# A change to a kernel

A Trainium2 kernel in raw Bass. Each change is traced through the code before it is run; then its result is given, and at the end why.

## The inputs

From the reference program:

~~~python
kernel_name = 'mk_gps_d1_gnn_r8_1a441d'
~~~

The reference program's inputs, by name, type and shape:

~~~text
x: float32 [6250, 256]
src: int32 [100000]
dst: int32 [100000]
L0_gnn_weight: float32 [256, 256]
L0_gnn_attn_l: float32 [4, 64]
L0_gnn_attn_r: float32 [4, 64]
L0_mix_w_qkv: float32 [1536, 256]
L0_mix_w_out: float32 [256, 512]
L0_mix_b_out: float32 [256]
L0_ffn_router_w1: float32 [256, 128]
L0_ffn_router_b1: float32 [128]
L0_ffn_router_w2: float32 [128, 6]
L0_ffn_router_b2: float32 [6]
L0_ffn_expert_w1: float32 [6, 256, 256]
L0_ffn_expert_b1: float32 [6, 256]
L0_ffn_expert_w2: float32 [6, 256, 256]
L0_ffn_expert_b2: float32 [6, 256]
L0_ffn_expert_w3: float32 [6, 256, 256]
L0_ffn_expert_b3: float32 [6, 256]
~~~

## The kernel

This version passes the check below. Parts that the changes do not touch are left out, as marked.

~~~python
import concourse.bass as bass
from concourse import mybir
from contextlib import ExitStack
FP32 = mybir.dt.float32
FP32R = mybir.dt.float32r
I32 = mybir.dt.int32
ALU = mybir.AluOpType
ACT = mybir.ActivationFunctionType
AX = mybir.AxisListType
N, D = 6250, 256
GH, GC = 4, 64
MH, MC = 8, 64
MI = MH * MC
E, F, RH = 6, 256, 128
EPS = 1e-5
P = 125
# ... lines 17 to 19 left out
KC = D // 128
AHEAD = 7
HALF = G // 2
Q = 10
GROUPS = T // Q
H = Q // 2
IN_G = 16 * 2 * H
# ... lines 27 to 53 stand in the diff
    with ctx:
        def sb(name, shape, dt=FP32):
            return ctx.enter_context(nc.sbuf_tensor(name, shape, dt))
        def sem(name):
            return ctx.enter_context(nc.semaphore(name))
        xt_tab = nc.dram_tensor("xt_tab", (N, XTW), FP32, kind="Internal").ap()
        al_tab = nc.dram_tensor("al_tab", (N, GH), FP32, kind="Internal").ap()
        tab0 = nc.dram_tensor("tab0", (E * REG + S, ROW), FP32, kind="Internal").ap()
        tab1 = nc.dram_tensor("tab1", (E * REG + S, ROW1), FP32, kind="Internal").ap()
        ident = sb("ident", [128, 128])
# ... lines 64 to 68 left out
        wkv_h, wkv_l = sb("wkv_h", [128, KC, 2 * MI], FP32R), sb("wkv_l", [128, KC, 2 * MI], FP32R)
        wg_h, wg_l = sb("wg_h", [128, KC, GW], FP32R), sb("wg_l", [128, KC, GW], FP32R)
        wq_sb = sb("wq_sb", [128, MI // 128, D])
        woT_sb = sb("woT_sb", [128, MI // 128, D])
        mix_w = sb("mix_w", [128, KC, D])
        rw1_sb = sb("rw1_sb", [128, KC, RH])
        rb1_sb = sb("rb1_sb", [RH, 1])
# ... lines 76 to 94 stand in the diff
        rs = sb("rs", [P, G])
        nmr = sb("nmr", [P, G])
        rs_all, nmr_all = sb("rs_all", [P, T + G]), sb("nmr_all", [P, T + G])
        work = sb("work", [128, 6 * MI])
        kv_raw = arena[:, 0:KC * 2 * MI].rearrange("p (c n) -> p c n", c=KC)
        g_at = KC * 2 * MI
# ... lines 101 to 125 left out
        idx_s, idx_d = sb("idx_s", [P, 2, H], I32), sb("idx_d", [P, 2, H], I32)
        lg = sb("lg", [P, 4, Q, EP])
        oh = sb("oh", [P, Q, 2, EP], FP32R)
        rk = sb("rk", [P, Q, 2, EP])
        tw = sb("tw", [P, 8, Q])
        posf = sb("posf", [P, Q, 2])
# ... lines 132 to 138 stand in the diff
        ntl = sb("ntl", [1, 2, EP])
        free = xring[:, :, :].rearrange("p g n -> p (g n)")
        ge_at = 2 * EP * NM
        gn_at = ge_at + 2 * NTT * E
        ncmp = free[0:1, 0:ge_at].rearrange("p (k e m) -> p k e m", k=2, e=EP)
        ends = sb("ends", [1, 2, EP])
        jj = sb("jj", [1, NTT])
        ge = free[0:1, ge_at:gn_at].rearrange("p (k j e) -> p k j e", k=2, j=NTT)
# ... lines 147 to 159 stand in the diff
        d_ps = ctx.enter_context(nc.psum_tensor("d_ps", [128, 512], FP32))
        def half_t(bank):
            return bank[:, 0:KC * 128].rearrange("p (c n) -> p c n", c=KC)
        ma_ps = [kv_ps[0][:, 0:512], kv_ps[0][:, 512:1024]]
# ... lines 164 to 171 stand in the diff
        centred, kvh_done = sem("centred"), sem("kvh_done")
        split_h, split_l = sem("split_h"), sem("split_l")
        bs_done, ag_done, sd_done, fin_done = sem("bs_done"), sem("ag_done"), sem("sd_done"), sem("fin_done")
        xn_ready, pt_ready, xh_ready, xl_ready = sem("xn_ready"), sem("pt_ready"), sem("xh_ready"), sem("xl_ready")
        k_ready, v_ready, xt_ready = sem("k_ready"), sem("v_ready"), sem("xt_ready")
        sqk_done, sqv_done, red_done, sse_done = sem("sqk_done"), sem("sqv_done"), sem("red_done"), sem("sse_done")
        pr_done, sr_done, rc_done = sem("pr_done"), sem("sr_done"), sem("rc_done")
        ks_ready, xts_done, dots_done = sem("ks_ready"), sem("xts_done"), sem("dots_done")
        xt_out = [sem(f"xt_out{h}") for h in range(2)]
        dT_done, a_done, as_done, m_done, mw_done = (sem("dT_done"), sem("a_done"), sem("as_done"),
                                                     sem("m_done"), sem("mw_done"))
        idx_done = sem("idx_done")
        g_in = [sem(f"g_in{b}") for b in range(2)]
        al_step, al_ready, ex_done = sem("al_step"), sem("al_ready"), sem("ex_done")
        xn1_done, t1_done, xT1_done, ma_done = sem("xn1_done"), sem("t1_done"), sem("xT1_done"), sem("ma_done")
        gp_done, gt_done, y2_done, x2_done = sem("gp_done"), sem("gt_done"), sem("y2_done"), sem("x2_done")
        bs2_done, ag2_done, sd2_done, fin2_done = sem("bs2_done"), sem("ag2_done"), sem("sd2_done"), sem("fin2_done")
        xn2_done, t2_done, xT2_done = sem("xn2_done"), sem("t2_done"), sem("xT2_done")
        rh_done, rhT_done, lg_done = sem("rh_done"), sem("rhT_done"), sem("lg_done")
        step_done, lgx_ready, ex2_done, d_ready, ex3_done = (sem("step_done"), sem("lgx_ready"), sem("ex2_done"),
                                                        sem("d_ready"), sem("ex3_done"))
        oh_ready, rk_done, row_ready = sem("oh_ready"), sem("rk_done"), sem("row_ready")
        sc_out = [sem(f"sc_out{g}") for g in range(Q)]
# ... lines 195 to 203 stand in the diff
        al_t = al_tab.rearrange("(p t) n -> p t n", t=T)
        W1, W2, RAW = 16 * 4, 16 * 12, 16 * 3
        def groups(engine, step):
            step(0, None, 0)
            with engine.Fori(0, GROUPS // 2) as it:
                step(it * 2 + 1, it * 2, 1)
                step(it * 2 + 2, it * 2 + 1, 0)
# ... lines 211 to 221 stand in the diff
            def chunks(w):
                return w.rearrange("(c p) n -> p c n", p=128)
            ev = [w.rearrange("e (c p) n -> e p c n", p=128) for w in (ew1, ew2, ew3)]
            def expert(at):
                for layer in range(3):
                    wide = weight_in[:, layer * LW:(layer + 1) * LW].rearrange("p (c n) -> p c n", c=KC)
                    sp.dma_start(wide, ev[layer][at, :, :, :].rearrange("a p c n -> (a p) c n")).then_inc(raw_in, 16)
            for g in range(G):
                if g == 2:
                    sp.dma_start(kv_raw, chunks(w_kv)).then_inc(w1_in, 16)
                    sp.dma_start(wg_raw[:, :, 0:D], chunks(w_g)).then_inc(w1_in, 16)
                    for s, a in enumerate((a_r, a_l)):
                        sp.dma_start(att_bc[:, s, :], a.rearrange("h c -> (h c)").partition_broadcast(128)).then_inc(w1_in, 16)
                sp.dma_start(xring[:, g, :], x_t[:, g, :]).then_inc(x_in[g], 16)
            expert(slice(0, 1))
            sp.dma_start(src_all[:, :], src[0:N].rearrange("(p t) -> p t", t=T)).then_inc(w2_in, 16)
            sp.dma_start(dst_all[:, :], dst[0:N].rearrange("(p t) -> p t", t=T)).then_inc(w2_in, 16)
            sp.dma_start(wq_sb[:, :, :], chunks(w_q)).then_inc(w2_in, 16)
            sp.dma_start(woT_sb[:, :, :], chunks(w_oT)).then_inc(w2_in, 16)
            sp.dma_start(bo_sb, b_out.partition_broadcast(33)).then_inc(w2_in, 16)
            sp.dma_start(rw1_sb[:, :, :], chunks(rw1)).then_inc(w2_in, 16)
# ... lines 243 to 251 stand in the diff
                    sp.dma_start(xring[:, g, :], x_t[:, at(g), :].rearrange("p a n -> p (a n)")).then_inc(x_in[g], 16)
                    if g == 3:
                        sp.wait_ge(split_l, it + 1)
# ... lines 255 to 258 left out
            def store(it, h):
                lo = HALF * h
                sp.wait_ge(xts_done, it * G + (1 + lo + HALF))
                sp.dma_start(xt_t[:, bass.ds(it * G + lo, HALF), :], xts[:, lo:lo + HALF, 0:XTW]).then_inc(xt_out[h], 16)
# ... lines 263 to 277 left out
            def fill_up(k):
                tab = (tab0, tab1)[k]
                rows = skip_rows[:, ROW1 - tab.shape[1]:ROW1]
                if k == 1:
                    sp.dma_start(tab[E * REG:E * REG + S, :], rows).then_inc(fill_out[k], 16)
                sp.load(end_regs, fill[0:1, k, 0:E])
                for reg in end_regs:
                    end = sp.snap(reg, min_val=0, max_val=(E - 1) * REG + N)
                    sp.dma_start(tab[bass.ds(end, S), :], rows).then_inc(fill_out[k], 16)
            fill_up(0)
            sp.wait_ge(tab_done, 1)
# ... lines 289 to 318 stand in the diff
                pool.memset(buf[:, :, :, :].bitcast(FP32), 0.0).then_inc(x_zero, 1)
            pool.memset(ident[:, :], 0.0).then_inc(pool_c, 1)
            pool.memset(tri[:, :].bitcast(FP32), 0.0).then_inc(pool_c, 1)
# ... lines 322 to 339 left out
            part = -(-S // Q)
            pool.wait_ge(pool_c, 12)
            for g in range(Q):
                lo, hi = g * part, min(g * part + part, S)
                pool.dma_start(tab0[E * REG + lo:E * REG + hi, :], skip_rows[lo:hi, D:ROW1]).then_inc(sc_out[g], 16)
            def wait_alone(semaphore, value):
                value = pool.to_reg(value)
                pool.wait_ge(pool_c, 1)
                pool.wait_ge(semaphore, value)
# ... lines 349 to 354 left out
            def gathers(n, b, at, turn):
# ... lines 356 to 362 left out
                for g in range(H):
                    pool.indirect_dma_start(out=alg[:, b, g, :], out_offset=None, in_=al_tab,
                                            in_offset=bass.IndirectOffsetOnAxis(ap=idx_s[:, b, g:g + 1], axis=0)
                                            ).then_inc(g_in[b], 16)
                    pool.indirect_dma_start(out=xtg[:, b, g, :], out_offset=None, in_=xt_tab,
                                            in_offset=bass.IndirectOffsetOnAxis(ap=idx_d[:, b, g:g + 1], axis=0)
# ... lines 369 to 376 left out
            pool.wait_ge(w2_in, W2)
            for b in range(2):
                gathers(b, b, slice(b * H, b * H + H), None)
            with pool.Fori(0, 2) as it:
                for b in range(2):
                    gathers(it * 2 + (2 + b), b, bass.ds(it * Q + (2 + b) * H, H), it)
            for n in range(GROUPS):
                scatters(n, n % 2)
                if n + 3 < GROUPS:
# ... lines 386 to 407 stand in the diff
            def stdev(h, value):
                lo = HALF * h
                act.wait_ge(ag_done, value)
                act.activation(sd[:, lo:lo + HALF], mv[:, lo:lo + HALF, 1], ACT.Sqrt, bias=eps_sb[0:P, 0:1]).then_inc(sd_done, 1)
            def upper(b):
                act.activation(x_h[:, b, :, 0:P], half_t(pt[b])[:, :, 0:P], ACT.Copy).then_inc(xh_ready, 1)
# ... lines 414 to 416 left out
            act.wait_ge(prep, PREP_EPS)
# ... lines 418 to 447 left out
            act.activation(a_sb, kv_ps[0][:, :].rearrange("p (b n) -> p b n", b=MI // 128), ACT.Copy,
                           scale=1.0 / N).then_inc(as_done, 1)
            act.wait_ge(m_done, 1)
            act.activation(mix_w[:, :, :], pt[0][:, :].rearrange("p (c n) -> p c n", c=KC), ACT.Copy).then_inc(mw_done, 1)
            def normal1(a, g):
# ... lines 453 to 456 left out
                act.activation(xn[:, g % 2, :], xring[:, j, :], ACT.Identity, bias=nmr_all[:, bass.ds(n, 1)],
                               scale=rs_all[:, bass.ds(n, 1)]).then_inc(xn1_done, 1)
# ... lines 459 to 465 left out
            def step(a, b, p):
                def softmax(h):
                    act.wait_ge(al_ready, a * 2 + (h + 1))
                    act.activation(al[:, 2, :, :], al[:, 1, :, :], ACT.Exp).then_inc(ex_done, 1)
                if b is not None:
                    act.wait_ge(ag2_done, b * Q + Q)
                    act.activation(sd[:, :], mv[:, :, 1], ACT.Sqrt, bias=eps_sb[0:P, 0:1]).then_inc(sd2_done, 1)
                if a is not None:
                    softmax(0)
                def normal2(g):
                    if g >= 2:
                        act.wait_ge(t2_done, b * Q + (g - 1))
                    act.activation(xnr[:, g % 2, :], xr[1 - p][:, g, 0:D], ACT.Identity,
                                   bias=xr[1 - p][:, g, C_NMR:C_NMR + 1],
                                   scale=xr[1 - p][:, g, C_R:C_R + 1]).then_inc(xn2_done, 1)
                def hidden(g):
                    act.wait_ge(rh_done, b * Q + (g + 1))
                    act.activation(rhT[:, g % 2, :], rh_ps[g % 2][:, 0:P], ACT.Relu, bias=rb1_sb[:, 0:1]).then_inc(rhT_done, 1)
                if b is not None:
                    act.wait_ge(fin2_done, b * 2 + 2)
                    normal2(0)
                for g in range(Q):
                    if a is not None:
                        upper1(a, g + 1)
                        normal1(a, g + 2)
                        if g == H - 1:
                            softmax(1)
                    if b is not None:
                        for q in B_TILES[g]:
                            if q + 1 < Q:
                                normal2(q + 1)
                            act.wait_ge(t2_done, b * Q + (q + 1))
                            act.activation(xTr[:, q % 2, :, 0:P], half_t(pt[1])[:, :, 0:P], ACT.Copy).then_inc(xT2_done, 1)
                            if q > 0:
                                hidden(q - 1)
                if b is not None:
                    hidden(Q - 1)
                    act.wait_ge(lgx_ready, b + 1)
                    act.activation(lg[:, 2, :, :], lg[:, 1, :, :], ACT.Exp).then_inc(ex2_done, 1)
# ... lines 505 to 542 stand in the diff
            def link(ins):
                done[0] += 1
                ins.then_inc(prep, 1)
                dve.wait_ge(prep, done[0])
# ... lines 547 to 549 left out
            def wait_alone(semaphore, value):
                value = dve.to_reg(value)
                dve.wait_ge(prep, 1)
                dve.wait_ge(semaphore, value)
# ... lines 554 to 556 left out
            def finish(h, n, at):
                lo = HALF * h
                part = slice(lo, lo + HALF)
# ... lines 560 to 566 left out
            def normal(j, b):
                dve.tensor_scalar(xn[:, b, :], xring[:, j, :], rs[:, j:j + 1], nmr[:, j:j + 1],
                                  ALU.mult, ALU.add).then_inc(xn_ready, 1)
# ... lines 570 to 582 left out
            for half in range(2):
# ... lines 584 to 588 left out
                for c in range(KC):
                    last = dve.tensor_tensor(kv_v[:, c, :, :], kv_v[:, c, :, :], mean_v[:, c, :].unsqueeze(2).to_broadcast([128, MH, MC]), ALU.add)
# ... lines 591 to 593 left out
            for s in range(2):
                link(dve.tensor_tensor(att_pr, wg_raw[:, :, 0:D], att_bc[:, s, :].unsqueeze(1).to_broadcast([128, KC, D]), ALU.mult))
                last = dve.reduce_sum(wg_raw[:, :, D + GH * s:D + GH * (s + 1)], att_pr.rearrange("p c (h n) -> p c h n", n=GC), axis=AX.X)
# ... lines 597 to 609 left out
            def prepare():
                dve.wait_ge(split_l, E)
                link(dve.memset(bo_hl[:, :].bitcast(FP32), 0.0))
                link(dve.memset(sel_hl[:, :].bitcast(FP32), 0.0))
                for q in (0, 32):
                    link(dve.memset(sel_hl[q:q + 1, :].bitcast(FP32), 1.0))
                dve.wait_ge(w2_in, W2)
# ... lines 617 to 622 stand in the diff
                dve.wait_ge(pool_c, 12)
                link(dve.tensor_copy(base[0:1, :, :], ebase[0:1, :, :]))
                assert done[0] == PREP_2, done[0]
            with dve.Fori(0, ITERS) as it:
# ... lines 627 to 666 left out
            def step(a, b, p):
                if b is not None:
                    row = xr[1 - p]
                    dve.wait_ge(sd2_done, b + 1)
                    dve.reciprocal(row[:, :, C_R], sd[:, :]).then_inc(fin2_done, 1)
                    dve.wait_ge(fin2_done, b * 2 + 1)
                    dve.scalar_tensor_tensor(row[:, :, C_NMR], mv[:, :, 0], -1.0, row[:, :, C_R], ALU.mult, ALU.mult).then_inc(fin2_done, 1)
                if a is not None:
                    sums(a, p)
                if b is not None:
                    route(b, 1 - p)
# ... lines 678 to 734 left out
            def route(b, p):
                row = xr[p]
                n = [0]
                def link(ins):
                    n[0] += 1
                    ins.then_inc(step_done, 1)
                    dve.wait_ge(step_done, b * R_STEPS + n[0])
# ... lines 742 to 796 left out
            for k in range(2):
# ... lines 798 to 800 left out
                tlink(dve.reduce_sum(tf[:, 1, k, :], gn[:, k, :, :], axis=AX.X))
                tlink(dve.tensor_tensor(tf[:, 2, k, :], jj[:, :], tf[:, 1, k, :], ALU.subtract))
                tlink(dve.tensor_scalar(tf[:, 3, k, :], ge[:, k, :, E - 1], -1.0, 1.0, ALU.mult, ALU.add))
                tlink(dve.tensor_tensor(tf[:, 4, k, :], tf[:, 2, k, :], tf[:, 3, k, :], ALU.mult))
                tlink(dve.tensor_scalar(tf[:, 5, k, :], tf[:, 4, k, :], float(S), None, ALU.mult))
# ... lines 806 to 842 stand in the diff
                for c in range(KC):
                    last = pe.transpose(half_t(bank)[:, c, 0:p], rows[:, c * 128:(c + 1) * 128], ident[0:p, 0:p])
                return last
            def product(outp, lane, w_h, w_l, xl, ready):
                for c in range(KC):
                    pe.matmul(outp, x_h[:, lane, c, :], w_h(c), start=c == 0, stop=False)
                    pe.matmul(outp, x_h[:, lane, c, :], w_l(c), start=False, stop=False)
                if ready is not None:
                    pe.wait_ge(xl, ready)
                for c in range(KC):
                    last = pe.matmul(outp, x_l[:, lane, c, :], w_h(c), start=False, stop=c == KC - 1)
                return last
# ... lines 855 to 860 left out
            def dots(b):
                for q in range(MI // 128):
                    at = slice(q * 128, (q + 1) * 128)
                    last = pe.matmul(d_ps[:, at], vs[:, b, at], ks[:, b, at], start=False, stop=False, skip_group_check=True)
# ... lines 865 to 885 left out
            for q in range(MI // 128):
                last = pe.matmul(kv_ps[0][:, q * D:(q + 1) * D], dotsT[:, q, :], woT_sb[:, q, :], start=True, stop=True)
# ... lines 888 to 890 left out
            for c in range(KC):
                for q in range(MI // 128):
                    last = pe.matmul(pt[0][:, c * D:(c + 1) * D], wq_sb[:, q, c * 128:(c + 1) * 128], a_sb[:, q, :],
# ... lines 894 to 903 left out
            def mix(a, g):
# ... lines 905 to 910 left out
                for c in range(KC):
                    last = pe.matmul(out_ps, xT[:, b, c, 0:P], mix_w[:, c, :], start=False, stop=c == KC - 1)
# ... lines 913 to 916 left out
            def step(a, b, p):
                def t2(g):
                    pe.wait_ge(xn2_done, b * Q + (g + 1))
                    if g > 0:
                        pe.wait_ge(xT2_done, b * Q + g)
                    transpose(pt[1], xnr[:, g % 2, :], P).then_inc(t2_done, 1)
                def hidden(g):
                    pe.wait_ge(xT2_done, b * Q + (g + 1))
                    for c in range(KC):
                        last = pe.matmul(rh_ps[g % 2][:, 0:P], rw1_sb[:, c, :], xTr[:, g % 2, c, 0:P], start=c == 0, stop=c == KC - 1)
                    last.then_inc(rh_done, 1)
                def logits(g):
                    pe.wait_ge(rhT_done, b * Q + (g + 1))
                    pe.matmul(lg_ps[:, g, :], rhT[:, g % 2, :], rw2_sb[:, :], start=False, stop=g == Q - 1,
                              skip_group_check=True).then_inc(lg_done, 1)
                if b is not None:
                    t2(0)
                    pe.matmul(lg_ps, ones[0:1, 0:P].bitcast(FP32), rb2_sb[0:1, :].unsqueeze(1).to_broadcast([1, Q, EP]), start=True, stop=False,
                              skip_group_check=True)
                for g in range(Q):
                    if a is not None:
                        mix(a, g + 1)
                        t1(a, g + 2)
                    if b is not None:
                        for q in B_TILES[g]:
                            if q + 1 < Q:
                                t2(q + 1)
                            hidden(q)
                            if q > 0:
                                logits(q - 1)
                if b is not None:
                    logits(Q - 1)
                    pe.wait_ge(oh_ready, b + 1)
                    pe.matmul(rk_ps, tri[:, :], oh[:, :, :, :], start=True, stop=False, skip_group_check=True)
                    pe.matmul(rk_ps, ones[:, :].bitcast(FP32), base[:, :, :].unsqueeze(1).to_broadcast([P, Q, 2, EP]), start=False, stop=False,
                              skip_group_check=True)
                    for g in range(Q - 1):
                        last = pe.matmul(rk_ps[:, g + 1:Q, :, :], ones[:, :],
                                         oh[:, g, :, :].unsqueeze(1).to_broadcast([P, Q - 1 - g, 2, EP]),
                                         start=False, stop=g == Q - 2, skip_group_check=True)
                    last.then_inc(rk_done, 1)
            groups(pe, step)
            pe.wait_ge(step_done, GROUPS * R_STEPS)
# ... lines 960 to 998 stand in the diff
    from concourse.bass_utils import run_bass_kernel_spmd as run
    wqkv = np.asarray(inputs["L0_mix_w_qkv"])
# ... lines 1001 to 1021 left out
~~~

## The check

Each version is built for the chip and then run in the instruction-level simulator with its race detector on. The run must end, and the outputs must be finite and agree with the reference within bounds. A version can fail by a data race, a semaphore race, a deadlock, NaN or inf, wrong values, a read of memory that it has not written, or a refusal by the build. The simulator fills memory that was never written with NaN and refuses most reads of bytes that still belong to an earlier tile.

## Change 1, to the kernel above

~~~diff
--- before.py
+++ after.py
@@ -27,27 +27,23 @@
 XTW = D + GH
 GW = D + 2 * GH
 S = 128
+HB = 2
 REG = N + S
 EP = 8
 NT = (N + E * (S - 1)) // S
-LEAD = 3
-U = 9
+PAIRS = NT // HB
+U = 7
+U1 = 5
+EL = 3
 ROW = D + 6
 C_NMR, C_R, C_W, C_TOK, C_POS = D, D + 1, D + 2, D + 4, D + 5
 ROW1 = D + ROW
 SKIP = 1 << 20
 LW = KC * F
 EW = 3 * LW
-ORDER = [("product", 1, 0), ("transpose", 0, 2), ("product", 1, 1), ("transpose", 1, 0),
-         ("product", 1, 2), ("transpose", 1, 1), ("product", 2, 0), ("transpose", 1, 2),
-         ("product", 2, 1), ("transpose", 2, 0), ("product", 2, 2), ("transpose", 2, 1),
-         ("product", 3, 0), ("transpose", 2, 2), ("product", 3, 1), ("transpose", 0, 0),
-         ("product", 3, 2), ("transpose", 0, 1)]
-NORMAL_AFTER = [(1, 0), (1, 2), (2, 1)]
-WEIGHT_AFTER = [(2, 2), (0, 0), (0, 1)]
 B_TILES = [(0, 1)] + [(g + 1,) for g in range(1, Q - 1)] + [()]
 AL_STEPS, R_STEPS = 6, 20
-PREP_EPS, PREP_W, PREP_2 = 1, 12, 23
+PREP_EPS, PREP_W, PREP_2 = 1, 12, 27
 def gps_layer(nc, x, src, dst, w_kv, w_q, w_oT, b_out, w_g, a_l, a_r, rw1, rb1, rw2, rb2,
               ew1, eb1, ew2, eb2, ew3, eb3, out):
     ctx = ExitStack()
@@ -76,19 +72,21 @@
         rw2_sb = sb("rw2_sb", [RH, EP])
         rb2_sb = sb("rb2_sb", [P, EP])
         we_h, we_l = sb("we_h", [128, E * EW], FP32R), sb("we_l", [128, E * EW], FP32R)
-        be_sb = sb("be_sb", [128, E * 3 * F])
+        be_sb = sb("be_sb", [128, E * 2 * F])
+        be_v = be_sb[:, :].rearrange("p (e l n) -> p e l n", e=E, l=2)
+        b3_hl = sb("b3_hl", [128, E * D], FP32R)
         bo_hl = sb("bo_hl", [128, D], FP32R)
-        sel_hl = sb("sel_hl", [128, S], FP32R)
+        sel_hl = sb("sel_hl", [128, 128], FP32R)
         src_all, dst_all = sb("src_all", [P, T], I32), sb("dst_all", [P, T], I32)
         weight_in = sb("weight_in", [128, Q * ROW])
         raw_e = weight_in[:, 0:EW]
         bo_sb = weight_in[0:33, EW:EW + D]
-        skip_rows = sb("skip_rows", [S, ROW1])
+        skip_rows = sb("skip_rows", [128, ROW1])
         eps_sb = sb("eps_sb", [128, 1])
-        arena = sb("arena", [128, U * ROW1])
+        arena = sb("arena", [128, U1 * HB * ROW1])
         xring = sb("xring", [P, G, D])
         xn = sb("xn", [P, 2, D])
-        x_h, x_l = sb("x_h", [128, 3, KC, 128], FP32R), sb("x_l", [128, 3, KC, 128], FP32R)
+        x_h, x_l = sb("x_h", [128, 2, KC, 128], FP32R), sb("x_l", [128, 2, KC, 128], FP32R)
         st = sb("st", [P, G, 6])
         mv = sb("mv", [P, G, 2])
         sd = sb("sd", [P, G])
@@ -132,7 +130,7 @@
         pos0 = sb("pos0", [P, 2, Q], I32)
         base = sb("base", [P, 2, EP])
         bsum = sb("bsum", [P, 2, EP])
-        NTT = NT + LEAD
+        NTT = NT
         NM = -(-N // S)
         cnt = sb("cnt", [1, 2, EP])
         nmul = sb("nmul", [1, NM])
@@ -147,13 +145,25 @@
         gn = free[0:1, gn_at:gn_at + 2 * NTT * E].rearrange("p (k j e) -> p k j e", k=2, j=NTT)
         tf = sb("tf", [1, 8, 2, NTT])
         tab_row = sb("tab_row", [1, 2, NTT], I32)
-        tab_e = sb("tab_e", [1, 2, NTT // 3, 4], I32)
+        tab_e = sb("tab_e", [1, 2, NTT], I32)
         fill = sb("fill", [1, 2, EP], I32)
-        rb = arena[:, :].rearrange("p (u n) -> p u n", u=U)
-        xe = sb("xe", [S, 3, D])
-        hs = sb("hs", [S, 3, D])
-        xnr = xe[0:P, :, :]
-        xTr = hs[:, :, :].rearrange("p b (c n) -> p b c n", c=KC)
+        rb = [(arena, weight_in)[u >= U1][:, at:at + HB * ROW1].rearrange("p (b n) -> p b n", b=HB)
+              for u in range(U) for at in (u % U1 * HB * ROW1,)]
+        WT = HB * KC * S
+        staged = sb("staged", [128, E * D])
+        xe = staged[:, 0:2 * HB * D].rearrange("p (a b n) -> p a b n", a=2, b=HB)
+        hs = staged[:, 2 * HB * D:2 * HB * D + 2 * D].rearrange("p (a c n) -> p a c n", a=2, c=KC)
+        b3_raw = staged[0:33, :]
+        def halves(rows, at):
+            return rows[:, at:at + WT].rearrange("p (b c n) -> p b c n", b=HB, c=KC)
+        def rows_of(rows, at):
+            return rows[:, at:at + HB * F].rearrange("p (b n) -> p b n", b=HB)
+        hs1, hs2 = rows_of(work, 0), rows_of(work, HB * F)
+        old_h, old_l = [w[:, :, :].rearrange("p c n -> p (c n)") for w in (wkv_h, wkv_l)]
+        in_h, h1_h, h2_h = [halves(old_h, WT * i) for i in range(3)]
+        in_l, h1_l, h2_l = [halves(old_l, WT * i) for i in range(3)]
+        xnr = xe[0:P, :, 0, :]
+        xTr = hs
         kv_ps = [ctx.enter_context(nc.psum_tensor(f"kv_ps{b}", [128, 2 * MI], FP32)) for b in range(2)]
         pt = [ctx.enter_context(nc.psum_tensor(f"pt{b}", [128, 512], FP32)) for b in range(2)]
         xt_ps = ctx.enter_context(nc.psum_tensor("xt_ps", [128, 512], FP32))
@@ -164,8 +174,13 @@
         rh_ps = [kv_ps[1][:, 0:512], kv_ps[1][:, 512:1024]]
         lg_ps = xt_ps[0:P, 0:Q * EP].rearrange("p (g e) -> p g e", g=Q)
         rk_ps = d_ps[0:P, 0:Q * 2 * EP].rearrange("p (g k e) -> p g k e", g=Q, k=2)
-        t_ps = [pt[0], pt[1], xt_ps]
-        l_ps = [kv_ps[0][:, 0:512], kv_ps[0][:, 512:1024], kv_ps[1][:, 0:512]]
+        def quad(bank):
+            return bank[:, 0:WT].rearrange("p (b c n) -> p b c n", b=HB, c=KC)
+        def two_rows(bank):
+            return bank[:, 0:HB * F].rearrange("p (b n) -> p b n", b=HB)
+        tin_ps, th1_ps, th2_ps = quad(pt[0]), quad(pt[1]), quad(xt_ps)
+        l1_ps, l2_ps = two_rows(kv_ps[0][:, 0:512]), two_rows(kv_ps[0][:, 512:1024])
+        l3_ps = [two_rows(kv_ps[1][:, 512 * b:512 * b + 512]) for b in range(2)]
         x_in = [sem(f"x_in{g}") for g in range(G)]
         w1_in, w2_in, raw_in = sem("w1_in"), sem("w2_in"), sem("raw_in")
         pool_c, prep, x_zero = sem("pool_c"), sem("prep"), sem("x_zero")
@@ -195,9 +210,12 @@
         cnt_done, tstep, tab_done, fill_out = sem("cnt_done"), sem("tstep"), sem("tab_done"), [sem(f"fill_out{k}") for k in range(2)]
         fill_ready = sem("fill_ready")
         r_in = [sem(f"r_in{u}") for u in range(U)]
-        xe_done, et_done, eh_done, el_done = sem("xe_done"), sem("et_done"), sem("eh_done"), sem("el_done")
-        l_done, hs_done = sem("l_done"), sem("hs_done")
-        o_done, w_done, z_done = sem("o_done"), sem("w_done"), sem("z_done")
+        xe_done, tin_done, in_h_done, in_l_done = sem("xe_done"), sem("tin_done"), sem("in_h_done"), sem("in_l_done")
+        l1_done, hs1_done, th1_done = sem("l1_done"), sem("hs1_done"), sem("th1_done")
+        h1_h_done, h1_l_done = sem("h1_h_done"), sem("h1_l_done")
+        l2_done, hs2_done, th2_done = sem("l2_done"), sem("hs2_done"), sem("th2_done")
+        h2_h_done, h2_l_done = sem("h2_h_done"), sem("h2_l_done")
+        l3_done, y_done = sem("l3_done"), sem("y_done")
         z_out = [sem(f"z_out{u}") for u in range(U)]
         x_t = x.rearrange("(p t) n -> p t n", t=T)
         xt_t = xt_tab.rearrange("(p t) n -> p t n", t=T)
@@ -211,11 +229,25 @@
             step(None, GROUPS - 1, 1)
         def first(n, count=1):
             return isinstance(n, int) and n < count
-        def experts(engine, regs, k, at):
-            engine.load(regs, tab_e[0:1, k, bass.ds(at, 1), 0:3].rearrange("p a l -> p (a l)"))
-            return [engine.snap(reg, min_val=0, max_val=E - 1) for reg in regs]
-        def output(k, u):
-            return rb[:, u, 0:D] if k == 0 else rb[:, u, D:2 * D]
+        def experts(engine, regs, k, j):
+            part = regs[(j // EL) % 2]
+            engine.load(part, tab_e[0:1, k, j * HB:(j + EL) * HB])
+            return [engine.snap(reg, min_val=0, max_val=E - 1) for reg in part]
+        def expert_regs(engine, name):
+            return [[engine.alloc_register(f"{name}{h}_{i}") for i in range(EL * HB)] for h in range(2)]
+        def tiles(engine, k, regs, step):
+            es = {}
+            for j in range(-1, PAIRS + 2):
+                if has(j) and j % EL == 0:
+                    for i, e in enumerate(experts(engine, regs, k, j)):
+                        es[j + i // HB, i % HB] = e
+                step(j, es)
+        def turn(n):
+            return n // U
+        def uses(u, n):
+            return (n - u + U - 1) // U
+        def has(j):
+            return 0 <= j < PAIRS
         block = ctx.enter_context(nc.Block())
         @block.sync
         def _(sp):
@@ -243,9 +275,9 @@
             sp.dma_start(rb1_sb[:, :], rb1.rearrange("(p a) -> p a", a=1)).then_inc(w2_in, 16)
             sp.dma_start(rw2_sb[:, 0:E], rw2).then_inc(w2_in, 16)
             sp.dma_start(rb2_sb[:, 0:E], rb2.partition_broadcast(P)).then_inc(w2_in, 16)
-            be_v = be_sb[:, :].rearrange("p (e l n) -> p e l n", e=E, l=3)
-            for layer, b in enumerate((eb1, eb2, eb3)):
+            for layer, b in enumerate((eb1, eb2)):
                 sp.dma_start(be_v[:, :, layer, :], b.partition_broadcast(128)).then_inc(w2_in, 16)
+            sp.dma_start(b3_raw, eb3.rearrange("e n -> (e n)").partition_broadcast(33)).then_inc(w2_in, 16)
             def reload(it, at, expert_at):
                 for g in range(G):
                     sp.wait_ge(xn_ready, it * G + (g + 1))
@@ -289,30 +321,26 @@
             sp.wait_ge(fill_out[0], 16 * E)
             for g in range(Q):
                 sp.wait_ge(sc_out[g], 16 * (GROUPS + 1))
-            def load(k, u, at, turn=None):
+            def load(k, j):
                 tab = (tab0, tab1)[k]
-                first = sp.value_load(tab_row[0:1, k, at], min_val=0, max_val=E * REG)
-                if turn is not None:
-                    sp.wait_ge(z_out[u], turn * 16 + 16 * (k * (NT // U) + 1))
-                sp.dma_start(rb[:, u, ROW1 - tab.shape[1]:ROW1], tab[bass.ds(first, S), :]).then_inc(r_in[u], 16)
+                n = k * PAIRS + j
+                for h in range(HB):
+                    first = sp.value_load(tab_row[0:1, k, j * HB + h:j * HB + h + 1], min_val=0, max_val=E * REG)
+                    if h == 0 and turn(n) > 0:
+                        sp.wait_ge(z_out[n % U], turn(n) * 16 * HB)
+                    sp.dma_start(rb[n % U][:, h, ROW1 - tab.shape[1]:ROW1], tab[bass.ds(first, S), :]).then_inc(r_in[n % U], 16)
             for k in range(2):
                 if k == 1:
                     sp.wait_ge(tab_done, 2)
                     for u in range(U):
-                        sp.wait_ge(z_out[u], 16 * (NT // U))
-                    sp.wait_ge(xe_done, NT + LEAD)
+                        sp.wait_ge(z_out[u], 16 * HB * uses(u, PAIRS))
                     sp.wait_ge(fill_out[1], 16 * (E + 1))
-                for u in range(U):
-                    load(k, u, slice(u, u + 1))
-                if k == 0:
-                    fill_up(1)
-                with sp.Fori(0, NT // U - 1) as it:
-                    for u in range(U):
-                        load(k, u, bass.ds(it * U + (U + u), 1), it)
-                for u in range(LEAD):
-                    load(k, u, slice(NT + u, NT + u + 1), NT // U - 1)
+                for j in range(PAIRS):
+                    load(k, j)
+                    if k == 0 and j == U - 1:
+                        fill_up(1)
             for u in range(U):
-                sp.wait_ge(z_out[u], 16 * 2 * (NT // U))
+                sp.wait_ge(z_out[u], 16 * HB * uses(u, 2 * PAIRS))
         @block.gpsimd
         def _(pool):
             for buf in (x_h, x_l):
@@ -386,22 +414,21 @@
                     for b in range(2):
                         gathers(n * 2 + (6 + b), b, slice(n * Q + (6 + b) * H, n * Q + (7 + b) * H), n + 2)
             for k in range(2):
-                with pool.Fori(0, NT // U) as it:
-                    for u in range(U):
-                        wait_alone(w_done, it * U + (k * NT + u + 1))
-                        pool.tensor_tensor(rb[:, u, 0:D], rb[:, u, 0:D], rb[:, u, D:2 * D], ALU.add).then_inc(z_done, 1)
-                        wait_alone(z_done, it * U + (k * NT + u + 1))
+                for j in range(PAIRS):
+                    u = (k * PAIRS + j) % U
+                    for h in range(HB):
+                        pool.wait_ge(y_done, (k * PAIRS + j) * HB + h + 1)
                         if k == 0:
                             pool.indirect_dma_start(
                                 out=tab1, out_offset=bass.IndirectOffsetOnAxis(
-                                    ap=rb[:, u, D + C_POS:D + C_POS + 1].bitcast(I32), axis=0),
-                                in_=rb[:, u, :], in_offset=None, bounds_check=E * REG - 1, oob_is_err=False
+                                    ap=rb[u][:, h, D + C_POS:D + C_POS + 1].bitcast(I32), axis=0),
+                                in_=rb[u][:, h, :], in_offset=None, bounds_check=E * REG - 1, oob_is_err=False
                             ).then_inc(z_out[u], 16)
                         else:
                             pool.indirect_dma_start(
                                 out=out, out_offset=bass.IndirectOffsetOnAxis(
-                                    ap=rb[:, u, D + C_TOK:D + C_TOK + 1].bitcast(I32), axis=0),
-                                in_=rb[:, u, 0:D], in_offset=None, bounds_check=N - 1, oob_is_err=False
+                                    ap=rb[u][:, h, D + C_TOK:D + C_TOK + 1].bitcast(I32), axis=0),
+                                in_=rb[u][:, h, 0:D], in_offset=None, bounds_check=N - 1, oob_is_err=False
                             ).then_inc(z_out[u], 16)
         @block.scalar
         def _(act):
@@ -505,38 +532,31 @@
                     act.wait_ge(d_ready, b + 1)
                     act.activation(tw[:, 5, :], tw[:, 4, :], ACT.Exp).then_inc(ex3_done, 1)
             groups(act, step)
-            def normal(k, j, it):
-                u, turn = j % U, j // U
-                loads = NT // U + (1 if u < LEAD else 0)
-                act.wait_ge(r_in[u], it * 16 + 16 * (k * loads + turn + 1))
-                act.activation(xe[:, j % 3, :], rb[:, u, D:2 * D], ACT.Identity,
-                               bias=rb[:, u, D + C_NMR:D + C_NMR + 1],
-                               scale=rb[:, u, D + C_R:D + C_R + 1]).then_inc(xe_done, 1)
-            def upper3(layer, lane, n):
-                act.wait_ge(et_done, n)
-                act.activation(x_h[:, lane, :, :], half_t(t_ps[lane]), ACT.Relu if layer else ACT.Copy).then_inc(eh_done, 1)
             for k in range(2):
-                nt = k * (NT * 3 + 2)
-                for j in range(LEAD):
-                    normal(k, j, 0)
-                for j in range(2):
-                    upper3(0, j, nt + j + 1)
-                with act.Fori(0, NT // U) as it:
-                    n, j = 2, LEAD
-                    for group in range(U // 3):
-                        for kind, layer, lane in ORDER:
-                            if kind == "product":
-                                continue
-                            n += 1
-                            upper3(layer, lane, it * (3 * U) + (nt + n))
-                            if (layer, lane) in NORMAL_AFTER:
-                                normal(k, j, it)
-                                j += 1
-                            if (layer, lane) in WEIGHT_AFTER:
-                                u = group * 3 + WEIGHT_AFTER.index((layer, lane))
-                                act.wait_ge(o_done, it * U + (k * NT + u + 1))
-                                act.activation(output(k, u), output(k, u), ACT.Copy,
-                                               scale=rb[:, u, D + C_W + k:D + C_W + k + 1]).then_inc(w_done, 1)
+                def normal(j):
+                    n = k * PAIRS + j
+                    act.wait_ge(r_in[n % U], 16 * HB * (turn(n) + 1))
+                    for h in range(HB):
+                        row = rb[n % U][:, h, :]
+                        act.activation(xe[:, j % 2, h, :], row[:, D:2 * D], ACT.Identity,
+                                       bias=row[:, D + C_NMR:D + C_NMR + 1],
+                                       scale=row[:, D + C_R:D + C_R + 1]).then_inc(xe_done, 1)
+                def step(j):
+                    done = k * PAIRS + j + 1
+                    if has(j + 1):
+                        act.wait_ge(tin_done, done + 1)
+                        act.activation(in_h, tin_ps, ACT.Copy).then_inc(in_h_done, 1)
+                    if has(j + 2):
+                        normal(j + 2)
+                    if has(j):
+                        act.wait_ge(th1_done, done)
+                        act.activation(h1_h, th1_ps, ACT.Relu).then_inc(h1_h_done, 1)
+                    if has(j - 1):
+                        act.wait_ge(th2_done, done - 1)
+                        act.activation(h2_h, th2_ps, ACT.Relu).then_inc(h2_h_done, 1)
+                normal(0)
+                for j in range(-1, PAIRS + 1):
+                    step(j)
         @block.vector
         def _(dve):
             done = [0]
@@ -617,6 +637,11 @@
                 link(dve.tensor_copy(bo_hl[0:1, :], bo_sb[0:1, :]))
                 link(dve.tensor_copy(bo_hl[32:33, :], bo_sb[32:33, :]))
                 link(dve.tensor_tensor(bo_hl[32:33, :], bo_sb[32:33, :], bo_hl[32:33, :].bitcast(FP32), ALU.subtract))
+                link(dve.memset(b3_hl[:, :].bitcast(FP32), 0.0))
+                b3 = b3_raw
+                link(dve.tensor_copy(b3_hl[0:1, :], b3[0:1, :]))
+                link(dve.tensor_copy(b3_hl[32:33, :], b3[32:33, :]))
+                link(dve.tensor_tensor(b3_hl[32:33, :], b3[32:33, :], b3_hl[32:33, :].bitcast(FP32), ALU.subtract))
                 link(dve.memset(rw2_sb[:, E:EP], 0.0))
                 link(dve.memset(rb2_sb[:, E:EP], -1e30))
                 link(dve.memset(base[:, :, :], 0.0))
@@ -806,37 +831,42 @@
                 tlink(dve.scalar_tensor_tensor(tf[:, 6, k, :], tf[:, 0, k, :], float(REG), tf[:, 5, k, :], ALU.mult, ALU.add))
                 tlink(dve.tensor_scalar(tf[:, 7, k, :], tf[:, 0, k, :], float(E - 1), None, ALU.min))
                 tlink(dve.tensor_copy(tab_row[:, k, :], tf[:, 6, k, :]))
-                dve.tensor_copy(tab_e[:, k, :, 0:3], tf[:, 7, k, :].rearrange("p (j l) -> p j l", l=3)).then_inc(tab_done, 1)
+                dve.tensor_copy(tab_e[:, k, :], tf[:, 7, k, :]).then_inc(tab_done, 1)
             dve.wait_ge(tab_done, 2)
-            e_regs = [dve.alloc_register(f"dve_e{i}") for i in range(3)]
-            def lower3(layer, lane, n):
-                dve.wait_ge(eh_done, n)
-                hi = x_h[:, lane, :, :].bitcast(FP32)
-                if layer:
-                    ins = dve.scalar_tensor_tensor(x_l[:, lane, :, :], half_t(t_ps[lane]), 0.0, hi, ALU.max, ALU.subtract)
-                else:
-                    ins = dve.tensor_tensor(x_l[:, lane, :, :], half_t(t_ps[lane]), hi, ALU.subtract)
-                ins.then_inc(el_done, 1)
+            dve_e = expert_regs(dve, "dve_e")
             for k in range(2):
-                nt, nl = k * (NT * 3 + 2), k * NT * 3
-                for j in range(2):
-                    lower3(0, j, nt + j + 1)
-                with dve.Fori(0, NT // U) as it:
-                    n, m, j, i = 2, 0, 0, 0
-                    for group in range(U // 3):
-                        es = experts(dve, e_regs, k, it * (U // 3) + group)
-                        for kind, layer, lane in ORDER:
-                            if kind == "transpose":
-                                n += 1
-                                lower3(layer, lane, it * (3 * U) + (nt + n))
-                                continue
-                            m += 1
-                            u = group * 3 + lane
-                            dve.wait_ge(l_done, it * (3 * U) + (nl + m))
-                            at = es[lane] * (3 * F) + (layer - 1) * F
-                            rows = output(k, u) if layer == 3 else hs[:, lane, :]
-                            dve.tensor_tensor(rows, l_ps[lane][:, 0:F], be_sb[:, bass.ds(at, F)],
-                                              ALU.add).then_inc(o_done if layer == 3 else hs_done, 1)
+                def plus_bias(rows, outp, layer, j, es, finished):
+                    for h in range(HB):
+                        at = es[j, h] * (2 * F) + layer * F
+                        dve.tensor_tensor(rows[:, h, :], outp[:, h, :], be_sb[:, bass.ds(at, F)], ALU.add).then_inc(finished, 1)
+                def plus_rows(j):
+                    n = k * PAIRS + j
+                    dve.wait_ge(l3_done, n + 1)
+                    for h in range(HB):
+                        row, w = rb[n % U][:, h, :], D + C_W + k
+                        dve.scalar_tensor_tensor(row[:, 0:D], l3_ps[n % 2][:, h, :], row[:, w:w + 1],
+                                                 row[:, D:2 * D] if k == 0 else row[:, 0:D],
+                                                 ALU.mult, ALU.add).then_inc(y_done, 1)
+                def step(j, es):
+                    done = k * PAIRS + j + 1
+                    if has(j):
+                        dve.wait_ge(l1_done, done)
+                        plus_bias(hs1, l1_ps, 0, j, es, hs1_done)
+                    if has(j + 1):
+                        dve.wait_ge(in_h_done, done + 1)
+                        dve.tensor_tensor(in_l, tin_ps, in_h.bitcast(FP32), ALU.subtract).then_inc(in_l_done, 1)
+                    if has(j - 1):
+                        dve.wait_ge(l2_done, done - 1)
+                        plus_bias(hs2, l2_ps, 1, j - 1, es, hs2_done)
+                    if has(j):
+                        dve.wait_ge(h1_h_done, done)
+                        dve.scalar_tensor_tensor(h1_l, th1_ps, 0.0, h1_h.bitcast(FP32), ALU.max, ALU.subtract).then_inc(h1_l_done, 1)
+                    if has(j - 2):
+                        plus_rows(j - 2)
+                    if has(j - 1):
+                        dve.wait_ge(h2_h_done, done - 1)
+                        dve.scalar_tensor_tensor(h2_l, th2_ps, 0.0, h2_h.bitcast(FP32), ALU.max, ALU.subtract).then_inc(h2_l_done, 1)
+                tiles(dve, k, dve_e, step)
         @block.tensor
         def _(pe):
             def transpose(bank, rows, p):
@@ -960,39 +990,53 @@
             pe.matmul(d_ps[0:P, 0:2 * EP], ones[:, :].bitcast(FP32), base[:, :, :].rearrange("p k e -> p (k e)"), start=True, stop=True).then_inc(cnt_done, 1)
             pe.wait_ge(split_l, E)
             pe.wait_ge(tab_done, 2)
-            e_regs = [pe.alloc_register(f"pe_e{i}") for i in range(3)]
+            pe_e = expert_regs(pe, "pe_e")
+            def turned(outp, rows):
+                for h in range(HB):
+                    for c in range(KC):
+                        last = pe.transpose(outp[:, h, c, :], rows[:, h, c * 128:(c + 1) * 128], ident[:, :])
+                return last
+            def expert_layer(outp, layer, hi, lo, e):
+                at = e * EW + layer * LW
+                if layer == 2:
+                    pe.matmul(outp, sel_hl[:, :], b3_hl[:, bass.ds(e * D, D)], start=True, stop=False)
+                for c in range(KC):
+                    w = bass.ds(at + c * F, F)
+                    pe.matmul(outp, hi[:, c, :], we_h[:, w], start=c == 0 and layer < 2, stop=False)
+                    pe.matmul(outp, hi[:, c, :], we_l[:, w], start=False, stop=False)
+                    last = pe.matmul(outp, lo[:, c, :], we_h[:, w], start=False, stop=c == KC - 1)
+                return last
             for k in range(2):
-                nt, nx, nh = k * (NT * 3 + 2), k * (NT + LEAD), k * NT * 2
-                if k == 1:
-                    pe.wait_ge(el_done, nt)
-                for j in range(2):
-                    pe.wait_ge(xe_done, nx + j + 1)
-                    transpose(t_ps[j], xe[:, j, :], S).then_inc(et_done, 1)
-                with pe.Fori(0, NT // U) as it:
-                    x_n, h_n, m = 2, 0, 0
-                    for group in range(U // 3):
-                        es = experts(pe, e_regs, k, it * (U // 3) + group)
-                        for kind, layer, lane in ORDER:
-                            if kind == "transpose":
-                                if layer == 0:
-                                    x_n += 1
-                                    pe.wait_ge(xe_done, it * U + (nx + x_n))
-                                    rows = xe[:, lane, :]
-                                else:
-                                    h_n += 1
-                                    pe.wait_ge(hs_done, it * (2 * U) + (nh + h_n))
-                                    rows = hs[:, lane, :]
-                                transpose(t_ps[lane], rows, S).then_inc(et_done, 1)
-                                continue
-                            m += 1
-                            e = es[lane]
-                            ready = it * (3 * U) + (nt + m)
-                            pe.wait_ge(eh_done, ready)
-                            at = e * EW + (layer - 1) * LW
-                            product(l_ps[lane][:, 0:F], lane,
-                                    lambda c, at=at: we_h[:, bass.ds(at + c * F, F)],
-                                    lambda c, at=at: we_l[:, bass.ds(at + c * F, F)],
-                                    el_done, ready).then_inc(l_done, 1)
+                def step(j, es):
+                    done = k * PAIRS + j + 1
+                    if has(j):
+                        pe.wait_ge(in_l_done, done)
+                        for h in range(HB):
+                            last = expert_layer(l1_ps[:, h, :], 0, in_h[:, h, :, :], in_l[:, h, :, :], es[j, h])
+                        last.then_inc(l1_done, 1)
+                    if has(j + 1):
+                        pe.wait_ge(xe_done, (done + 1) * HB)
+                        turned(tin_ps, xe[:, (j + 1) % 2, :, :]).then_inc(tin_done, 1)
+                    if has(j - 1):
+                        pe.wait_ge(h1_l_done, done - 1)
+                        for h in range(HB):
+                            last = expert_layer(l2_ps[:, h, :], 1, h1_h[:, h, :, :], h1_l[:, h, :, :], es[j - 1, h])
+                        last.then_inc(l2_done, 1)
+                    if has(j):
+                        pe.wait_ge(hs1_done, done * HB)
+                        turned(th1_ps, hs1).then_inc(th1_done, 1)
+                    if has(j - 2):
+                        n = done - 3
+                        pe.wait_ge(h2_l_done, n + 1)
+                        if n >= 2:
+                            pe.wait_ge(y_done, (n - 1) * HB)
+                        for h in range(HB):
+                            last = expert_layer(l3_ps[n % 2][:, h, :], 2, h2_h[:, h, :, :], h2_l[:, h, :, :], es[j - 2, h])
+                        last.then_inc(l3_done, 1)
+                    if has(j - 1):
+                        pe.wait_ge(hs2_done, (done - 1) * HB)
+                        turned(th2_ps, hs2).then_inc(th2_done, 1)
+                tiles(pe, k, pe_e, step)
 def kernel(**inputs):
     import numpy as np
     import concourse.bacc as bacc
~~~

### Trace

1. Hunks in order.
 - Constants: HB=2, NT=(6250+762)//128=54, PAIRS=27, U=7, U1=5, EL=3; PREP_2 goes 23→27; LEAD and ORDER are gone.
 - SBUF: be_sb keeps two layers; b3_hl is new; sel_hl keeps its size; arena has 5180 columns; x_h/x_l have two lanes; NTT=54; tab_e is flat. rb becomes seven views over arena and weight_in; staged holds xe, hs and b3_raw; hs1/hs2 lie in work; in/h1/h2 halves lie in wkv_h/wkv_l.
 - PSUM: tin in pt0, th1 in pt1, th2 in xt_ps, l1/l2 in the banks of kv_ps[0], l3 in the two banks of kv_ps[1].
 - Semaphores: one per stage, plus y_done; r_in and z_out have seven each.
 - Helpers, SP bias loads, SP tile loads, Pool scatters, the ACT loop, DVE preparation, the tab_e write, the DVE loop and the PE loop.

2. Space. Bytes per partition: arena +2072; x_h and x_l −1024 each; be_sb −6144 against b3_hl +6144; xe+hs 6144 against staged 6144; tf −192; tab_row −24; tab_e 608→432; jj −12. The net is about −380, so nothing grows. Semaphores: 15 new names against 8 dropped, and r_in/z_out lose four, so +3. The left-out lines hide the total, but the growth is small.

3. View bounds. rb[4] ends at 5·1036=5180, the arena width. rb[5] is weight_in 0:1036 and rb[6] is 1036:2072, inside Q*ROW=2620. staged: xe 0:1024, hs 1024:1536. WT=2·2·128=512, so the three halves end at 1536 of 2048 columns. hs1/hs2 end at 1024 of 3072. quad and two_rows are 512 fp32 each, exactly one bank.

4. Does W2 still match? w2_in gets src, dst, wq, woT, bo, rw1, rb1, rw2, rb2 (9), two biases and b3_raw: 12, and `W2 = 16 * 12`. prepare gains four `link` calls, and 23+4=27. The b3 split waits for `dve.wait_ge(w2_in, W2)` first.

5. b3_raw overlaps xnr and xTr. Does ACT overwrite it before the split reads it? normal2 follows `act.wait_ge(fin2_done, ...)`, which DVE raises in the grouped steps. The call of prepare is in left-out lines; this fin2_done order depends on it standing before the grouped steps.

6. Layer 3 bias. sel_hl rows 0 and 32 are 1, and b3_hl holds high and low parts there with zeros elsewhere. The matmul with start=True writes b3, and then `start=c == 0 and layer < 2` is False, so the rest accumulate. Each half's start clears the bank's bits; PSUM page of the Trainium skill: data is not cleared, and h=0's group is already complete when h=1 starts. The two groups are never open together.

7. DMA slots. Tile n uses slot n%7 and SP waits `z_out ≥ turn*32`. n=0..6: no wait. n=7: slot 0, 32, both scatters of tile 0. n=27: slot 6, turn 3, 96; tiles 6, 13, 20 gave 96. uses(5,27)=28//7=4 (5,12,19,26); uses(6,27)=3; uses(5,54)=55//7=7 and uses(6,54)=7. Each wait is for the full total of all increments issued so far, so two DMAs sharing a semaphore cannot satisfy it early, the hazard the DMA page of the Trainium skill gives. ACT waits 32·(turn+1), also a full total.

8. The removed `sp.wait_ge(xe_done, NT + LEAD)` protected prefetched slots that had no scatter. Every slot now has a scatter behind y_done, which follows l3, hence tin and ACT's read. That closes the removal. weight_in as slots 5 and 6: its users are raw_e, bo_sb and the scatter rows; SP waits sc_out for all groups and tab_done before any load, so those accesses precede it.

9. PE, steady step j (n=27k+j). L1(j) waits in_l_done n+1; tin(j+1) waits xe_done 2(n+2); L2(j−1) waits h1_l_done n; th1(j) waits hs1_done 2(n+1); L3(j−2) waits h2_l_done n−1 and, from its tile 2, y_done for two tiles earlier; th2(j−1) waits hs2_done 2n. The increments agree: two per pair for xe, hs1, hs2, y; one elsewhere.

10. Overwrites in PSUM. l1_ps(j) after hs1(j−1): waited at th1(j−1). tin_ps(j+1) after in_l(j): waited at L1(j), and in_l itself follows ACT's in_h. l2_ps(j−1): th2(j−2) waited hs2. th1_ps(j): L2(j−1) waited h1_l. th2_ps(j−1): L3(j−2) waited h2_l. l3 banks alternate and wait for y. Could ACT and DVE read one bank together? DVE waits in_h_done, h1_h_done or h2_h_done first, so no collision.

11. Overwrites in SBUF. ACT writes in_h(j+1) after tin_done(j+1), which PE issues after L1(j); the TensorE page of the Trainium skill gives matmuls completing in program order. h1_h(j) follows th1(j), after L2(j−1); h2_h(j−1) follows th2(j−1), after L3(j−2). hs1(j+1) follows L1(j+1), after th1(j). xe[j%2] is rewritten by normal(j+2) after tin_done(j+1).

12. Pass boundary. k=0 finishes at j=28 on PE and DVE, j=27 on ACT, which is h2_h(26). k=1 normal(0) writes xe[0], last used by tile 26; ACT waited tin_done 27 at j=25. k=1 tin(0) follows PE's in_l_done 27 wait. th1(0) follows h1_l_done 27 from j=27, th2(0) follows h2_l_done 27 from j=28. No wait is lost.

13. Cycle question, j=0. PE L1(0) needs in_l(0) from DVE step −1, which needs in_h(0) and tin(0). PE tin(1) needs normal(1), done by ACT in step −1. th1(0) needs hs1(0), DVE's first act. In a middle step, DVE's plus_rows(j−2) waits L3(j−2), which needs h2_l(j−2) from DVE step j−1; h2_l(j−1) comes after and needs th2(j−1), placed after L3. A load for j+2 needs the scatter of j−5. No circle.

14. Experts. tab_e 0:6 feeds six registers; windows alternate halves. At j=6 half 0 is reloaded, while the oldest use is es[4], in half 1. At j=3, es[1] and es[2] are still in half 0. 27/3=9 windows end at index 54=NTT. `snap` freezes each value. Peak live snaps are about 12; the register limit is not stated.

15. Arithmetic and rows. k=0: row[0:D]=l3·w0+row[D:2D]; the old code scaled then added the same. k=1: l3·w1+row[0:D]. Each instruction reads one PSUM tensor and at most one SBUF tensor, legal. The scatter for k=0 reads all 518 columns: 0:256 from DVE, 256:518 loaded. Pool waits `y_done` 2n+h+1 per half. For k=1, SP waits all z_out and `fill_out[1]` 16·7.

16. Weighing. No fault stands. The riskiest new access is slots 5 and 6 in weight_in, closed by the sc_out waits before the first load; next is the reuse of wkv_h/wkv_l, closed by tin_done behind PE's earlier matmuls. Remaining doubt lies in register pressure of the unrolled code and in left-out uses of x_h lanes and work. The forecast is a pass.

Verdict before the run: it passes the check (chance of passing: 82 in 100).

### Result

The version passed the check. It also gave the right result on a Trainium2 chip.

## Why change 1 passed

A near version failed with a data race:

~~~text
PsumBankConflict: PSUM bank conflict (core 0): DVE READ(kv_ps1) and the earlier PE WRITE(kv_ps1) both use PSUM bank 2, partitions 0-31, and nothing orders them: the earlier instruction is PE instruction #1893 and engine DVE is only synchronized with PE instructions through #1886.
Prior Instruction I-9596 :  PE Matmult out=[dt.float32@kv_ps1_set+256:[[1024, 128], [1, 256]]] in=[dt.float32r@we_h_set:R[PE_tmp_9590][[9216, 128], [1, 256]], dt.float32r@wkv_l_set+1408:[[2048, 128], [1, 128]]] start_tensor_calc=False stop_tensor_calc=True tile_size=(128, 128) tile_position=(0, 0)  update:S[l3_done]++1
[cut]
~~~

From that version to this one:

~~~diff
--- before.py
+++ after.py
@@ -842,7 +842,7 @@
                 def plus_rows(j):
                     n = k * PAIRS + j
+                    dve.wait_ge(l3_done, n + 1)
                     for h in range(HB):
                         row, w = rb[n % U][:, h, :], D + C_W + k
-                        dve.wait_ge(l3_done, n * HB + h + 1)
                         dve.scalar_tensor_tensor(row[:, 0:D], l3_ps[n % 2][:, h, :], row[:, w:w + 1],
                                                  row[:, D:2 * D] if k == 0 else row[:, 0:D],
@@ -1032,5 +1032,6 @@
                             pe.wait_ge(y_done, (n - 1) * HB)
                         for h in range(HB):
-                            expert_layer(l3_ps[n % 2][:, h, :], 2, h2_h[:, h, :, :], h2_l[:, h, :, :], es[j - 2, h]).then_inc(l3_done, 1)
+                            last = expert_layer(l3_ps[n % 2][:, h, :], 2, h2_h[:, h, :, :], h2_l[:, h, :, :], es[j - 2, h])
+                        last.then_inc(l3_done, 1)
                     if has(j - 1):
                         pe.wait_ge(hs2_done, (done - 1) * HB)
~~~

The place most easily broken is the layer 3 bank. `two_rows` puts both halves of a pair in one 2 KiB bank of `kv_ps[1]`, columns 0:256 and 256:512. DVE must not read half 0 while PE still writes half 1. Here `last.then_inc(l3_done, 1)` stands after the loop over `h`, and `dve.wait_ge(l3_done, n + 1)` stands before both reads. Reuse of the bank is held by `pe.wait_ge(y_done, (n - 1) * HB)`, which covers both reads of pair n-2.

The near version incremented `l3_done` per half and waited `n * HB + h + 1`. Its message names a PE write at `kv_ps1_set+256`, the second half. The stationary offset 1408 is 1024+256+128, so `h2_l` with h=1, c=1. A layer 3 call has 1+2·3=7 matmuls, and 1886+7=1893: DVE was ordered only behind half 0, while the named write is the last of half 1. The columns are disjoint, but the bank and partitions are the same.

The deciding rule is in both the message and the skill's PSUM page: accesses by two engines must be ordered by bank and 32-partition quadrant, not by address. That page reports a hardware error and wrong reads for such overlap; the near version's chip behaviour is not run.

The trace in hindsight. The forecast was right. Steps 9 and 10 carry it: one `l3_done` per pair, and "l3 banks alternate and wait for y". Step 10 is incomplete: it asks only whether "ACT and DVE read one bank together" and never whether DVE reads one half while PE writes the other. Step 16 therefore names slots 5 and 6 of `weight_in` as riskiest instead of the shared l3 bank.

Step 5 rests on the unprinted call of `prepare`, step 2 on an unprinted space total, and step 14 guesses about register pressure. The build settles space and registers. The simulator pass finds no race from the early `staged` reuse or from the left-out uses of `x_h` and `work`.

To carry over. When a change packs two accumulation groups into one PSUM bank and the same 32-partition quadrants, check that a reader on another engine is ordered against the matmuls of both groups, as here by waiting for the last matmul of both, and that the next write there waits for all of the reads.
